# A change to a kernel

A Trainium2 kernel in raw Bass. Each change is traced through the code before it is run; then its result is given, and at the end why.

## The inputs

From the reference program:

~~~python
kernel_name = 'mk_xattn_ffn_d2_seqx_r4_b1fe95'
~~~

The reference program's inputs, by name, type and shape:

~~~text
x: float32 [4, 512, 256]
ctx_1024: float32 [4, 1024, 256]
mask_BxS2_bk0: bool [4, 1024]
L0_xattn_ln_x_g: float32 [256]
L0_xattn_ln_x_b: float32 [256]
L0_xattn_ln_l_g: float32 [256]
L0_xattn_ln_l_b: float32 [256]
L0_xattn_q_gamma: float32 [64]
L0_xattn_k_gamma: float32 [64]
L0_xattn_W_q: float32 [256, 256]
L0_xattn_W_kv: float32 [256, 512]
L0_xattn_W_out: float32 [256, 256]
L0_xattn_b_out: float32 [256]
L0_ffn_gate_w: float32 [16, 256]
L0_ffn_w_gate: float32 [16, 256, 128]
L0_ffn_w_up: float32 [16, 256, 128]
L0_ffn_w_down: float32 [16, 128, 256]
L0_ffn_ws_gate: float32 [256, 128]
L0_ffn_ws_up: float32 [256, 128]
L0_ffn_ws_down: float32 [128, 256]
L1_ffn_ln1_weight: float32 [256]
L1_ffn_ln1_bias: float32 [256]
L1_ffn_ln2_weight: float32 [256]
L1_ffn_ln2_bias: float32 [256]
L1_ffn_qkv_weight: float32 [384, 256]
L1_ffn_proj_weight: float32 [256, 256]
L1_ffn_router_weight: float32 [16, 256]
L1_ffn_moe_w1: float32 [16, 512, 256]
L1_ffn_moe_w2: float32 [16, 256, 512]
~~~

## The kernel

This version passes the check below. Parts that the changes do not touch are left out, as marked.

~~~python
from contextlib import ExitStack
import numpy as np
import concourse.bass as bass
from concourse import mybir
F32 = mybir.dt.float32
F32R = mybir.dt.float32r
F16 = mybir.dt.float16
I32 = mybir.dt.int32
U32 = mybir.dt.uint32
U8 = mybir.dt.uint8
ALU = mybir.AluOpType
ACT = mybir.ActivationFunctionType
AX = mybir.AxisListType
P = 128
B, S, D = 4, 512, 256
KC = D // P
TB = S // P
# ... lines 18 to 24 left out
E = 16
# ... lines 26 to 68 left out
    def wait_done(self, eng, key):
        eng.wait_ge(self.unit_done, self.done(key))
    def wait_evacuated(self, eng, key):
        eng.wait_ge(self.evacuated(key), self.unit[key] // self.n + 1)
def build(nc, a, out):
    ctx = ExitStack()
    with ctx:
# ... lines 76 to 83 left out
        before = sb("before", [P, P], F16)
# ... lines 85 to 142 left out
        hn = place(at, "hn", [P, 1, TB, D])
# ... lines 144 to 150 left out
        xnT = place(at, "xnT", [P, 2, KC, S])
        kstack = place(at, "kstack", [P, H0, KT0 * P], F32R)
        vals = place(at, "vals", [P, KT0, D])
        ksq = place(at, "ksq", [P, NPAIR, S])
# ... lines 155 to 160 left out
        qhi = place(at, "qhi", [P, H0, S], F32R)
        qlo = place(at, "qlo", [P, H0, S], F32R)
# ... lines 163 to 166 left out
        probs = place(at, "probs", [P, 3, 2, S])
        psums = place(at, "psums", [P, 2, 2 * S])
        rden = place(at, "rden", [P, S])
        attnT = place(at, "attnT", [P, NPAIR, S])
# ... lines 171 to 207 left out
        e_gu = place(at, "e_gu", [P, KC, E, 2 * M0])
        e_dn = place(at, "e_dn", [P, E, D])
# ... lines 210 to 218 left out
        h_rows = nc.dram_tensor("h_rows", (NT * P, D), F32).ap()
# ... lines 220 to 226 left out
        wb_loaded = sem("wb_loaded")
# ... lines 228 to 232 left out
        ln_applied = sem("ln_applied")
        bias_added = sem("bias_added")
        khi_ready = sem("khi_ready")
        rkey_ready = sem("rkey_ready")
        rq_ready = sem("rq_ready")
        qdup_ready = sem("qdup_ready")
        qhi_ready = sem("qhi_ready")
        exp_consts_ready = sem("exp_consts_ready")
        pv_done = sem("pv_done")
        psums_added = sem("psums_added")
        attn_evacuated = sem("attn_evacuated")
        x_updated = sem("x_updated")
        hn_stored = sem("hn_stored")
        picks_ready = sem("picks_ready")
        rrow_ready = sem("rrow_ready")
        rowhot_ready = sem("rowhot_ready")
        out_stored = sem("out_stored")
        e_loaded = sem("e_loaded")
        shared_mid = sem("shared_mid")
        shared_added = sem("shared_added")
        tilehot_ready = sem("tilehot_ready")
        eslot_ready = sem("eslot_ready")
        slots_ready = sem("slots_ready")
        gathered = [sem(f"gathered{i}") for i in range(NXG)]
        silu_ready = sem("silu_ready")
        y_stored = [sem(f"y_stored{i}") for i in range(3)]
        y_gathered = [sem(f"y_gathered{i}") for i in range(NYG)]
        combined = sem("combined")
        ctx_n_loaded = sem("ctx_n_loaded")
        ctx_t_loaded = sem("ctx_t_loaded")
        wd_loaded = sem("wd_loaded")
        cmax_ready = sem("cmax_ready")
        x2_done = sem("x2_done")
        att_diff = sem("att_diff")
        att_exp = sem("att_exp")
        att_done = sem("att_done")
        x3_done = sem("x3_done")
        l_stored = sem("l_stored")
        rl_diff = sem("rl_diff")
        rl_exp = sem("rl_exp")
        picks2_ready = sem("picks2_ready")
        places2_ready = sem("places2_ready")
        hots2_ready = sem("hots2_ready")
        slots2_ready = sem("slots2_ready")
        gathered2 = [sem(f"gathered2_{i}") for i in range(NXG)]
        w_loaded = [sem(f"w_loaded{i}") for i in range(NW)]
        y2_stored = [sem(f"y2_stored{i}") for i in range(3)]
        y2_gathered = [sem(f"y2_gathered{i}") for i in range(NYG)]
        finished = sem("finished")
        ring = BankRing(ring_psum, NRING, unit_done, evacuated)
        def col(name):
            i = COLS.index(name)
            return cols[:, i:i + 1]
        def row(name):
            o, n = ROWS[name]
            return rows[:, o:o + n]
        ln_order = [0, 1]
# ... lines 290 to 300 stand in the diff
            if i % B == 2 and i // B + 1 < TB:
                ln_order.append(("c", i // B + 1))
            if i % B == 1 and 5 <= i < 5 + NT:
                ln_order.append(("d", (i - 5) // B))
            if i % B == 2 and 10 <= i:
                ln_order.append(("l", (i - 10) // B))
        ln_at = {k: i for i, k in enumerate(ln_order)}
        def step(b, p, j):
            return (b * NPAIR + p) * KT0 + j
        def tile_of(n):
            return n % B * TB + n // B
        def add_shared(pool, t):
            ring.wait_evacuated(pool, ("sy", t))
            pool.tensor_tensor(x[:, t, :], x[:, t, :], ysb[:, t % 2, :], ALU.add).then_inc(shared_added, 1)
        block = ctx.enter_context(nc.Block())
        @block.tensor
        def _(pe):
            def transposes(g):
                pe.wait_ge(ln_applied, ln_at[g] + 1)
                for k in range(KC):
                    bank = ring.take(pe, ("xT", g, k))
                    for t in range(TB):
                        last = pe.transpose(bank[:, t * P:(t + 1) * P], xn[:, g % 2, t, k * P:(k + 1) * P], ident[:, :])
                    last.then_inc(unit_done, 1)
            def projections(g):
                project_keys(g)
                project_rows(g)
            def project_keys(g):
                for k in range(KC):
                    ring.wait_evacuated(pe, ("xT", g, k))
                for p in range(NPAIR):
                    bank = ring.take(pe, ("kT", g, p))
                    for k in range(KC):
                        last = pe.matmul(bank, wkv[:, k, p * P:(p + 1) * P], xnT[:, g % 2, k, :],
                                         start=(k == 0), stop=(k == KC - 1))
                    last.then_inc(unit_done, 1)
            def project_rows(g):
                if g % 3 == 0:
                    for i in range(2):
                        token_major(("q", g, i), g, i, wq[:, :, :])
                for i in range(2):
                    token_major(("v", g, i), g, i, wkv[:, :, D:2 * D])
            def token_major(key, g, i, w):
                bank = ring.take(pe, key)
                for t in range(2):
                    for k in range(KC):
                        last = pe.matmul(bank[:, t * D:(t + 1) * D],
                                         xnT[:, g % 2, k, (2 * i + t) * P:(2 * i + t + 1) * P], w[:, k, :],
                                         start=(k == 0), stop=(k == KC - 1))
                last.then_inc(unit_done, 1)
            def key_squares(g):
                bank = ring.take(pe, ("ss", g))
                for p in range(NPAIR):
                    pe.wait_ge(khi_ready, g * NPAIR + p + 1)
                    for t in range(TB):
# ... lines 356 to 384 left out
            def denominators(b, p):
                m = b * NPAIR + p
                pe.wait_ge(psums_added, KT0 * (m + 1))
                bank = ring.take(pe, ("den", b, p))
                for h in range(2):
                    last = pe.matmul(bank[h * DH0:(h + 1) * DH0, :], ones[:, 0:DH0], psums[:, m % 2, h * S:(h + 1) * S],
                                     start=True, stop=True, skip_group_check=True)
                last.then_inc(unit_done, 1)
            def out_projection(b):
                for i in range(2):
                    bank = ring.take(pe, ("wo", b, i))
                    pe.wait_ge(attn_evacuated, NPAIR * (b + 1))
                    for t in range(2):
                        for p in range(NPAIR):
                            last = pe.matmul(bank[:, t * D:(t + 1) * D], attnT[:, p, (2 * i + t) * P:(2 * i + t + 1) * P],
                                             wout[:, p, :], start=(p == 0), stop=(p == NPAIR - 1))
                    last.then_inc(unit_done, 1)
            def expert_norm_transposes(b):
                pe.wait_ge(ln_applied, ln_at["h", b] + 1)
                for k in range(KC):
                    bank = ring.take(pe, ("hT", b, k))
                    for t in range(TB):
                        last = pe.transpose(bank[:, t * P:(t + 1) * P], hn[:, 0, t, k * P:(k + 1) * P], ident[:, :])
                    last.then_inc(unit_done, 1)
            def router(b):
                for k in range(KC):
                    ring.wait_evacuated(pe, ("hT", b, k))
                bank = ring.take(pe, ("gate", b))
                for t in range(TB):
                    for k in range(KC):
                        last = pe.matmul(bank[:, t * E:(t + 1) * E], hT[:, k, (TB * b + t) * P:(TB * b + t + 1) * P],
                                         gate_w[:, k, :], start=(k == 0), stop=(k == KC - 1))
                last.then_inc(unit_done, 1)
            def ranks(b):
                pe.wait_ge(picks_ready, b + 1)
                bank = ring.take(pe, ("rank", b))
                n = TB * E
                pe.matmul(bank[:, 0:n], before[:, :], chosen[:, TB * b:TB * b + TB, :].rearrange("p t e -> p (t e)"),
                          start=True, stop=False)
                last = pe.matmul(bank[:, 0:n], ones16[:, :],
                                 earlier[:, TB * b:TB * b + TB, :].rearrange("p t e -> p (t e)"), start=False, stop=True)
                if b == B - 1:
                    last = pe.matmul(bank[:, n:n + E], ones16[:, :], earlier[:, NT, :], start=True, stop=True)
                last.then_inc(unit_done, 1)
            pe.wait_ge(consts_made, 1)
            transposes(0)
            pe.wait_ge(wa_loaded, 48)
            for b in range(B):
                g = 3 * b
                if b == 0:
                    project_keys(g)
                project_rows(g)
                if b == 0:
                    transposes(g + 1)
                transposes(g + 2)
                key_squares(g)
                projections(g + 1)
# ... lines 442 to 461 stand in the diff
                            ranks(b - 1)
                    weigh(b, p, KT0 - 2)
                    weigh(b, p, KT0 - 1)
                denominators(b, 1)
                if b + 1 < B:
                    transposes(g + 4)
                    project_keys(g + 3)
                out_projection(b)
            expert_norm_transposes(B - 1)
            router(B - 1)
            def shared_up(t):
                bank = ring.take(pe, ("sgu", t))
                for k in range(KC):
                    last = pe.matmul(bank[:, 0:2 * M0], hT[:, k, t * P:(t + 1) * P], sh_gu[:, k, :],
                                     start=(k == 0), stop=(k == KC - 1))
                last.then_inc(unit_done, 1)
            def shared_turn(t):
                pe.wait_ge(shared_mid, t + 1)
                bank = ring.take(pe, ("smT", t))
                pe.transpose(bank[:, 0:P], mid[:, t % 2, :], ident[:, :]).then_inc(unit_done, 1)
            def shared_down(t):
                ring.wait_evacuated(pe, ("smT", t))
                bank = ring.take(pe, ("sy", t))
                pe.matmul(bank[:, 0:D], midT[:, t % 2, :], sh_dn[:, :], start=True, stop=True).then_inc(unit_done, 1)
            for i in range(NT + 2):
                if i < NT:
                    shared_up(i)
                if i == 5:
                    ranks(B - 1)
                if 1 <= i <= NT:
                    shared_turn(i - 1)
                if i >= 2:
                    shared_down(i - 2)
            def slot_sources(key, n):
                bank = ring.take(pe, key)
                for t in range(NT):
                    for k in range(2):
                        last = pe.matmul(bank[:, 0:n], rowhot[:, t, k, :], tilehot[:, t, k, 0:n],
                                         start=(t == 0 and k == 0), stop=(t == NT - 1 and k == 1))
                last.then_inc(unit_done, 1)
            pe.wait_ge(rowhot_ready, B)
            pe.wait_ge(tilehot_ready, 1)
            slot_sources(("source", 0), NSLOT0)
            expert = {}
            def slot_turn(s):
                pe.wait_ge(gathered[s % NXG], 16 * (s // NXG + 1))
                bank = ring.take(pe, ("xgT", s))
                for k in range(KC):
                    last = pe.transpose(bank[:, k * P:(k + 1) * P], xg[:, s % NXG, k * P:(k + 1) * P], ident[:, :])
                last.then_inc(unit_done, 1)
                expert[s] = pe.value_load(eslot_i[0:1, s:s + 1], min_val=0, max_val=E - 1)
            def slot_up(s):
                ring.wait_evacuated(pe, ("xgT", s))
                bank = ring.take(pe, ("gu", s))
                for k in range(KC):
                    last = pe.matmul(bank[:, 0:2 * M0], xgT[:, s % 3, k * P:(k + 1) * P],
                                     e_gu[:, k, bass.ds(expert[s], 1), :], start=(k == 0), stop=(k == KC - 1))
# ... lines 519 to 523 left out
            def slot_down(s):
                ring.wait_evacuated(pe, ("mT", s))
                bank = ring.take(pe, ("y", s))
                pe.matmul(bank[:, 0:D], midT[:, s % 2, :], e_dn[:, bass.ds(expert[s], 1), :],
                          start=True, stop=True).then_inc(unit_done, 1)
            pe.wait_ge(eslot_ready, 1)
            pe.wait_ge(e_loaded, 32)
# ... lines 531 to 539 left out
            def turn_tokens(key, ln_key, src):
                pe.wait_ge(ln_applied, ln_at[ln_key] + 1)
# ... lines 542 to 632 left out
                if i % B == 3 and 11 <= i < 11 + NT:
                    router2((i - 11) // B)
            pe.wait_ge(picks2_ready, 1)
            bank = ring.take(pe, ("rank2", 0))
            pe.matmul(bank[:, 0:NT * E], before[:, :], chosen[:, :, :].rearrange("p t e -> p (t e)"), start=True, stop=False)
            pe.matmul(bank[:, 0:NT * E], ones16[:, :], earlier[:, 0:NT, :].rearrange("p t e -> p (t e)"),
                      start=False, stop=True).then_inc(unit_done, 1)
            pe.wait_ge(hots2_ready, 2)
            slot_sources(("source", 1), NSLOT1)
            def expert_turn(e):
                for k in range(KC):
                    bank = ring.take(pe, ("eT", e, k))
                    for r in range(RT1):
                        s, n = e * RT1 + r, min(P, CAP1 - r * P)
                        if k == 0:
                            pe.wait_ge(gathered2[s % NXG], 16 * (s // NXG + 1))
                        last = pe.transpose(bank[:, r * P:r * P + n], xg2[0:n, s % NXG, k * P:(k + 1) * P], ident[0:n, 0:n])
                    last.then_inc(unit_done, 1)
            def expert_up(e):
                for k in range(KC):
                    ring.wait_evacuated(pe, ("eT", e, k))
                pe.wait_ge(w_loaded[e % NW], 32 * (e // NW + 1))
                for f in range(FC1):
                    bank = ring.take(pe, ("h1", e, f))
                    for k in range(KC):
                        last = pe.matmul(bank[:, 0:CAP1], w1[:, e % NW, k, f * P:(f + 1) * P], eT[:, e % 2, k, :],
                                         start=(k == 0), stop=(k == KC - 1))
                    last.then_inc(unit_done, 1)
            def expert_down(e):
                for f in range(FC1):
                    ring.wait_evacuated(pe, ("h1", e, f))
                for r in range(RT1):
                    n = min(P, CAP1 - r * P)
                    bank = ring.take(pe, ("h2", e, r))
                    for f in range(FC1):
                        last = pe.matmul(bank[0:n, 0:D], h1[:, e % 2, f, r * P:r * P + n], w2[:, e % NW, f, :],
                                         start=(f == 0), stop=(f == FC1 - 1))
                    last.then_inc(unit_done, 1)
            expert_turn(0)
            for e in range(E):
                expert_up(e)
                if e + 1 < E:
                    expert_turn(e + 1)
                expert_down(e)
        @block.sync
        def _(sp):
            for b in range(B):
                sp.dma_start(x[:, TB * b:TB * b + TB, :], a["x"][b].rearrange("(t p) d -> p t d", p=P)).then_inc(x_loaded[b], 16)
                if b == 0:
                    sp.dma_start(cols[:, :], a["cols"]).then_inc(small_loaded, 16)
                    sp.dma_start(rows[:, :], a["rows"]).then_inc(small_loaded, 16)
                    sp.dma_start(mask8[:, :], a["mask"]).then_inc(small_loaded, 16)
            def load_ctx(c):
                if c >= 2:
                    g = (c - 2) // 2 * 3 + (c - 2) % 2 + 1
# ... lines 688 to 693 stand in the diff
            sp.dma_start(sh_gu[:, :, :], a["sh_gu"]).then_inc(wb_loaded, 16)
            sp.dma_start(sh_dn[:, :], a["sh_dn"]).then_inc(wb_loaded, 16)
            sp.dma_start(qkv_w[:, :, :], a["qkv_w"]).then_inc(wd_loaded, 16)
            sp.dma_start(proj_w[:, :, :], a["proj_w"]).then_inc(wd_loaded, 16)
            sp.dma_start(router_w[:, :, :], a["router_w"]).then_inc(wd_loaded, 16)
            for b in range(B):
# ... lines 700 to 711 stand in the diff
                if s % 2 == 0 and s // 2 < KC * B:
                    b, k = divmod(s // 2, KC)
                    sp.dma_start(ctx_t[:, k, b, :], a["ctxT"][:, k, b, :]).then_inc(ctx_t_loaded, 16)
                elif s % 2 == 0 and s // 2 < KC * B + 2 * B:
                    b, half = divmod(s // 2 - KC * B, 2)
                    sp.dma_start(ctx_n[:, b, half * 4:half * 4 + 4, :],
                                 a["ctx"][b, half * 512:half * 512 + 512, :].rearrange("(t p) d -> p t d", p=P)).then_inc(ctx_n_loaded, 16)
            def load_expert(e):
                if e == 0:
                    ring.wait_done(sp, ("co", NT - 1))
                if e >= NW:
                    ring.wait_done(sp, ("h2", e - NW, RT1 - 1))
                sp.dma_start(w1[:, e % NW, :, :], a["w1"][e]).then_inc(w_loaded[e % NW], 16)
                sp.dma_start(w2[:, e % NW, :, :], a["w2"][e]).then_inc(w_loaded[e % NW], 16)
            for c in range(TB):
                if c == TB - 1:
                    for e in range(NW):
                        load_expert(e)
                sp.wait_ge(ln_applied, ln_at["l", c] + 1)
                sp.dma_start(l_rows.rearrange("(s c p) d -> p s c d", s=B, c=TB)[:, :, c, :], l_n[:, :, :]).then_inc(l_stored, 16)
            for e in range(E):
                for r in range(RT1):
                    n, j = min(P, CAP1 - r * P), e * RT1 + r
                    ring.wait_evacuated(sp, ("h2", e, r))
                    sp.dma_start(y2_rows[e * CAP1 + r * P:e * CAP1 + r * P + n, :], y2[0:n, j % 3, :]).then_inc(y2_stored[j % 3], 16)
                if e + NW < E:
                    load_expert(e + NW)
            for t in range(NT):
                sp.wait_ge(finished, t + 1)
                sp.dma_start(out[t // TB, t % TB * P:(t % TB + 1) * P, :], x[:, t, :]).then_inc(out_stored, 16)
            sp.wait_ge(out_stored, 16 * NT)
        @block.gpsimd
        def _(pool):
            count = [0]
            def link(ins):
                count[0] += 1
                ins.then_inc(pool_step, 1)
                pool.wait_ge(pool_step, count[0])
            link(pool.memset(ident[:, :], 0.0))
            link(pool.affine_select(out=ident[:, :], in_=ident[:, :], compare_op=ALU.not_equal, fill=1.0, base=0,
                                    pattern=[[-1, P]], channel_multiplier=1))
            pool.memset(ones[:, :], 1.0)
            pool.memset(ones16[:, :], 1.0)
            pool.memset(zero16[:, :], 0.0)
            pool.memset(earlier[:, 0, :], 0.0)
            link(pool.memset(headsel[:, :], 1.0))
            link(pool.affine_select(out=headsel[:, 0:1], in_=headsel[:, 0:1], compare_op=ALU.is_gt, fill=0.0, base=DH0,
                                    pattern=[[0, 1]], channel_multiplier=-1))
            link(pool.affine_select(out=headsel[:, 1:2], in_=headsel[:, 1:2], compare_op=ALU.is_ge, fill=0.0, base=-DH0,
                                    pattern=[[0, 1]], channel_multiplier=1))
            link(pool.affine_select(out=before[:, :], in_=ones16[:, :], compare_op=ALU.is_gt, fill=0.0, base=0,
                                    pattern=[[1, P]], channel_multiplier=-1))
            pool.iota(iota[:, :], pattern=[[1, P]], base=0, channel_multiplier=0, allow_small_or_imprecise_dtypes=True)
            pool.iota(token_id[:, :], pattern=[[P, NT]], base=0, channel_multiplier=1, allow_small_or_imprecise_dtypes=True)
            pool.iota(thresholds[:, :], pattern=[[P, E]], base=0, channel_multiplier=0, allow_small_or_imprecise_dtypes=True).then_inc(consts_made, 1)
            def add_bias(b):
                pool.wait_ge(ln_applied, ln_at[3 * b] + 1)
# ... lines 769 to 790 left out
            for t in range(NT):
                ring.wait_evacuated(pool, ("sgu", t))
                if t == 0:
                    ring.wait_done(pool, ("wo", B - 1, 1))
# ... lines 795 to 802 left out
            pool.wait_ge(hn_stored, 16 * B)
            for s in range(NSLOT0):
                if s >= NXG:
                    ring.wait_done(pool, ("xgT", s - NXG))
                pool.indirect_dma_start(xg[:, s % NXG, :], None, h_rows,
# ... lines 808 to 846 left out
        def _(act):
# ... lines 848 to 858 left out
            def keys(g):
                b, gg = divmod(g, 3)
                for p in range(NPAIR):
# ... lines 862 to 868 left out
                    span = slice(gg * S, (gg + 1) * S)
# ... lines 870 to 874 left out
            def copies_part(key, dst, n):
                ring.wait_done(act, key)
                act.activation(dst, ring.bank(key)[:, 0:n], ACT.Copy).then_inc(ring.evacuated(key), 1)
            def values(g):
                b, gg = divmod(g, 3)
                if gg == 0 and b:
                    act.wait_ge(pv_done, step(b, 0, 0))
                for i in range(2):
                    copies(("v", g, i), vals[:, gg * TB + 2 * i:gg * TB + 2 * i + 2, :].rearrange("p t d -> p (t d)"))
            def queries(b):
                if b:
                    act.wait_ge(qdup_ready, 2 * b)
                for i in range(2):
                    copies(("q", 3 * b, i), qn[:, 2 * i:2 * i + 2, :].rearrange("p t d -> p (t d)"))
            def query_high(b):
                if b:
                    ring.wait_done(act, ("s", b - 1, NPAIR - 1, KT0 - 1, 1))
                for h in range(H0):
                    ring.wait_done(act, ("qT", b, h))
                    act.activation(qhi[:, h, :], ring.bank(("qT", b, h)), ACT.Copy, scale=gqk[:, :]).then_inc(qhi_ready, 1)
            def exps(b, p, j):
                n = step(b, p, j)
                if n >= 3:
                    act.wait_ge(pv_done, n - 2)
                    act.wait_ge(psums_added, n - 2)
                if p == 0 and j % TB == 0:
                    act.wait_ge(rkey_ready, 3 * b + j // TB + 1)
                for h in range(2):
                    key = ("s", b, p, j, h)
                    ring.wait_done(act, key)
                    act.activation(probs[:, n % 3, h, :], ring.bank(key), ACT.Exp,
                                   bias=lbias[:, :] if j < TB else mbias[:, b, j - TB:j - TB + 1],
                                   scale=rkey[:, b % 2, j, 2 * p + h:2 * p + h + 1]).then_inc(ring.evacuated(key), 1)
            def expert_norm_turned(b):
                for k in range(KC):
                    copies(("hT", b, k), hT[:, k, b * S:(b + 1) * S])
            def router_exp(b):
                key = ("gate", b)
                ring.wait_done(act, key)
                if b:
                    act.wait_ge(picks_ready, b)
                act.activation(rexp[:, :], ring.bank(key)[:, 0:TB * E], ACT.Exp, scale=-1.0).then_inc(ring.evacuated(key), 1)
            evac_turned(0)
            for b in range(B):
                g = 3 * b
                if b == 0:
                    keys(g)
                queries(b)
                values(g)
                if b == 0:
                    evac_turned(g + 1)
                    act.wait_ge(exp_consts_ready, 1)
                evac_turned(g + 2)
                keys(g + 1)
                values(g + 1)
# ... lines 930 to 944 stand in the diff
            expert_norm_turned(B - 1)
            router_exp(B - 1)
            for i in range(NT + 2):
                if i < NT:
                    key = ("sgu", i)
                    ring.wait_done(act, key)
                    if i >= 2:
                        act.wait_ge(shared_mid, i - 1)
                    act.activation(up[:, i % 2, :], ring.bank(key)[:, M0:2 * M0], ACT.Copy)
                    act.activation(silu[:, i % 2, :], ring.bank(key)[:, 0:M0], ACT.Silu).then_inc(ring.evacuated(key), 1)
                if 1 <= i <= NT:
                    t = i - 1
                    if t >= 2:
                        ring.wait_done(act, ("sy", t - 2))
                    copies_part(("smT", t), midT[:, t % 2, :], P)
                if i >= 2:
                    t = i - 2
                    if t >= 2:
                        act.wait_ge(shared_added, t - 1)
                    copies_part(("sy", t), ysb[:, t % 2, :], D)
            for i in range(NSLOT0 + 3):
                if 1 <= i <= NSLOT0:
                    s = i - 1
                    key = ("gu", s)
                    ring.wait_done(act, key)
                    if s >= 2:
                        ring.wait_evacuated(act, ("gu", s - 2))
                    act.activation(silu[:, s % 2, :], ring.bank(key)[:, 0:M0], ACT.Silu).then_inc(silu_ready, 1)
                if i >= 3:
                    s = i - 3
                    if s >= 3:
                        act.wait_ge(y_stored[s % 3], 16 * (s // 3))
                    if s == 0:
                        act.wait_ge(shared_added, NT)
                    copies_part(("y", s), ysb[:, s % 3, :], D)
            for k in range(KC):
                copies(("uT", 0, k), uT[:, k, :])
            for i in range(NSTEP):
                if i < NT:
                    if i >= 2:
                        ring.wait_done(act, ("cp", i - 2, 1))
                        if i >= 3:
                            act.wait_ge(x2_done, i - 2)
                    act.wait_ge(cmax_ready, i + 1)
                    for half in range(2):
                        key = ("cs", i, half)
                        act.activation(cprob[:, i % 2, half * 512:(half + 1) * 512], ring.bank(key), ACT.Exp,
                                       bias=cmax[:, i % 2, 3:4], scale=CSCALE,
                                       accum_out=csum[:, i % 3, half:half + 1]).then_inc(ring.evacuated(key), 1)
                if 1 <= i <= NT:
                    if i >= 3:
                        ring.wait_done(act, ("co", i - 3))
                    copies(("cp", i - 1, 0), cprobT[:, (i - 1) % 2, 0:512])
                c, phase = divmod(i, B)
                if phase == 3 and c + 1 < TB:
# ... lines 1000 to 1047 left out
        def _(dve):
# ... lines 1049 to 1066 left out
            def normalize(key):
                i = ln_at[key]
# ... lines 1069 to 1105 left out
                elif kind == "h":
                    dst = hn[:, 0, :, :]
                    if key[1]:
                        dve.wait_ge(hn_stored, 16 * key[1])
# ... lines 1110 to 1131 left out
                last.then_inc(ln_applied, 1)
# ... lines 1133 to 1140 left out
            def key_low(g):
                gg = g % 3
                span = slice(gg * S, (gg + 1) * S)
# ... lines 1144 to 1193 left out
            def normalize_attention(b, p):
# ... lines 1195 to 1200 left out
                if b and p == 0:
                    ring.wait_done(dve, ("wo", b - 1, 1))
                dve.tensor_tensor(attnT[:, p, :], acc_psum[:, m % 2, :], rden[:, :], ALU.mult).then_inc(attn_evacuated, 1)
            def add_attention(b):
                dve.wait_ge(bias_added, b + 1)
                for i in range(2):
                    key = ("wo", b, i)
# ... lines 1208 to 1210 left out
                for i in range(2):
                    ring.wait_evacuated(dve, ("wo", b, i))
# ... lines 1213 to 1235 left out
                link(last)
                link(dve.tensor_tensor(chosen[:, ts, :], pick[:, 0, ts, :], pick[:, 1, ts, :], ALU.add))
                for t in range(TB * b, TB * b + TB):
                    last = dve.tensor_tensor(earlier[:, t + 1, :], earlier[:, t, :], chosen[:, t, :], ALU.add)
                    if t < TB * b + TB - 1:
                        link(last)
                last.then_inc(picks_ready, 1)
            def place_choices(b):
                key = ("rank", b)
                ts = slice(TB * b, TB * b + TB)
                ring.wait_done(dve, key)
                counted = ring.bank(key)[:, 0:TB * E].rearrange("p (t e) -> p t e", e=E)
                for k in range(2):
                    tmp = ptmp[:, k * TB:(k + 1) * TB, :]
                    ins = dve.tensor_tensor(tmp, pick[:, k, ts, :], counted, ALU.mult)
                    if k == 1 and b < B - 1:
                        ins.then_inc(ring.evacuated(key), 1)
                        ring.wait_evacuated(dve, key)
                    else:
                        link(ins)
                    link(dve.tensor_reduce(rank[:, ts, k], tmp, AX.X, ALU.add))
                if b == B - 1:
                    dve.tensor_copy(etiles[:, 0, :], ring.bank(key)[:, TB * E:(TB + 1) * E]).then_inc(ring.evacuated(key), 1)
                link(dve.tensor_copy(rank_i[:, ts, :], rank[:, ts, :]))
                link(dve.tensor_scalar(part_i[:, ts, :], rank_i[:, ts, :], P - 1, None, ALU.bitwise_and))
                link(dve.tensor_copy(rrow[:, ts, :], part_i[:, ts, :]))
                link(dve.tensor_scalar(part_i[:, ts, :], rank_i[:, ts, :], P.bit_length() - 1, None, ALU.arith_shift_right))
                dve.tensor_copy(rtile[:, ts, :], part_i[:, ts, :]).then_inc(rrow_ready, 1)
            dve.wait_ge(small_loaded, 48)
            dve.wait_ge(consts_made, 1)
            normalize(0)
            evac_turned(0)
            normalize(1)
            link(dve.tensor_tensor(gqk[:, :], col("gamma_q"), col("gamma_k"), ALU.mult))
            link(dve.tensor_scalar(gqk[:, :], gqk[:, :], DH0 ** -0.5, None, ALU.mult))
            link(dve.tensor_tensor(gbound[:, 0:DH0], row("gamma_q"), row("gamma_k"), ALU.mult))
            link(dve.tensor_reduce(gbound[:, DH0:DH0 + 1], gbound[:, 0:DH0], AX.X, ALU.max, apply_absolute_value=True))
            link(dve.tensor_scalar(gbound[:, DH0 + 1:DH0 + 2], gbound[:, DH0:DH0 + 1], -(DH0 ** 0.5), 80.0, ALU.mult, ALU.add))
            link(dve.tensor_scalar(lbias[:, :], gbound[:, DH0 + 1:DH0 + 2], 0.0, None, ALU.min))
            flat = mbias[:, :, :].rearrange("p b t -> p (b t)")
            link(dve.tensor_scalar(flat, mask8[:, :].bitcast(U8), BIG, -BIG, ALU.mult, ALU.add))
            dve.tensor_scalar(flat, flat, lbias[:, 0:1], None, ALU.add).then_inc(exp_consts_ready, 1)
            for b in range(B):
                g = 3 * b
                normalize(g + 2)
                if b == 0:
                    key_low(g)
                query_norms(b)
                if b == 0:
                    evac_turned(g + 1)
                evac_turned(g + 2)
                key_sums(g)
                key_low(g + 1)
                query_low(b)
                key_sums(g + 1)
                if b + 1 < B:
# ... lines 1292 to 1313 stand in the diff
                    evac_turned(g + 4)
                    key_low(g + 3)
                add_attention(b)
            normalize(("h", B - 1))
            choose(B - 1)
            place_choices(B - 1)
            link(dve.tensor_tensor(ecmp[:, 0:E, :], bc(etiles[:, 0, :], 2, E), bc(thresholds[:, :], 1, E), ALU.is_gt))
            link(dve.tensor_reduce(etiles[:, 1, :], ecmp[:, 0:E, :], AX.X, ALU.add))
            link(dve.tensor_tensor_scan(etiles[:, 2, :], etiles[:, 1, :], zero16[:, :], 0.0, ALU.add, ALU.add))
            link(dve.tensor_tensor(etiles[:, 0, :], etiles[:, 2, :], etiles[:, 1, :], ALU.subtract))
            for k in range(2):
                link(dve.tensor_tensor(ptmp[:, :, :], pick[:, k, :, :], bc(etiles[:, 0, :], 1, NT), ALU.mult))
                link(dve.tensor_reduce(dest_f[:, :, k], ptmp[:, :, :], AX.X, ALU.add))
            link(dve.tensor_tensor(rtile[:, :, :], rtile[:, :, :], dest_f[:, :, :], ALU.add))
            ins = dve.tensor_scalar(dest_f[:, :, :], rtile[:, :, :], float(P), None, ALU.mult)
            link(ins)
            row_b = B - 1
            for t in range(TB * row_b, NT):
                for k in range(2):
                    last = dve.tensor_scalar(rowhot[:, t, k, :], iota[:, :], rrow[:, t, k:k + 1], None, ALU.is_equal)
            last.then_inc(rowhot_ready, 1)
            for t in range(NT):
                for k in range(2):
                    last = dve.tensor_scalar(tilehot[:, t, k, 0:NSLOT0], iota[:, 0:NSLOT0], rtile[:, t, k:k + 1],
                                             token_id[:, t:t + 1], ALU.is_equal, ALU.mult)
            last.then_inc(tilehot_ready, 1)
            link(dve.tensor_tensor(ecmp[:, 0:NSLOT0, :], bc(etiles[:, 2, :], 1, NSLOT0), bc(iota[:, 0:NSLOT0], 2, E), ALU.is_le))
            link(dve.tensor_reduce(eslot[:, 0:NSLOT0], ecmp[:, 0:NSLOT0, :], AX.X, ALU.add))
            dve.tensor_scalar(eslot_i[:, 0:NSLOT0], eslot[:, 0:NSLOT0], float(E - 1), None, ALU.min).then_inc(eslot_ready, 1)
            dve.tensor_tensor(slot_u[:, :, :], dest_f[:, :, :], rrow[:, :, :], ALU.add)
            ring.wait_done(dve, ("source", 0))
            dve.tensor_copy(source[:, 0:NSLOT0], ring.bank(("source", 0))[:, 0:NSLOT0]).then_inc(ring.evacuated(("source", 0)), 1)
            ring.wait_evacuated(dve, ("source", 0))
            link_to = dve.tensor_copy(eslot[:, 0:1], eslot_i[:, 0:1])
            link_to.then_inc(slots_ready, 1)
            def copy_out(key, dst, n):
                ring.wait_done(dve, key)
                dve.tensor_copy(dst, ring.bank(key)[:, 0:n]).then_inc(ring.evacuated(key), 1)
            for i in range(NSLOT0 + 3):
                if i < NSLOT0:
                    if i >= 3:
                        ring.wait_done(dve, ("gu", i - 3))
                    copy_out(("xgT", i), xgT[:, i % 3, :], D)
                if 1 <= i <= NSLOT0:
                    s = i - 1
                    key = ("gu", s)
                    dve.wait_ge(silu_ready, s + 1)
                    if s >= 2:
                        ring.wait_done(dve, ("mT", s - 2))
                    dve.tensor_tensor(mid[:, s % 2, :], silu[:, s % 2, :], ring.bank(key)[:, M0:2 * M0],
                                      ALU.mult).then_inc(ring.evacuated(key), 1)
                if 2 <= i <= NSLOT0 + 1:
                    s = i - 2
                    if s >= 2:
                        ring.wait_done(dve, ("y", s - 2))
                    copy_out(("mT", s), midT[:, s % 2, :], P)
# ... lines 1370 to 1380 left out
            normalize(("c", 0))
# ... lines 1382 to 1440 left out
            def start_hidden(c):
                i = ln_at["d", c]
                if c >= 2:
                    dve.wait_ge(ln_applied, ln_at["l", c - 2] + 1)
# ... lines 1445 to 1448 left out
            def add_hidden(c):
                dve.wait_ge(ln_applied, ln_at["d", c] + 1)
# ... lines 1451 to 1485 left out
            for i in range(NSTEP):
# ... lines 1487 to 1497 left out
                if phase == 2 and c + 1 < TB:
# ... lines 1499 to 1501 left out
                    normalize(("c", c + 1))
                if phase == 1 and 0 <= c - 1 < TB:
                    normalize(("d", c - 1))
# ... lines 1505 to 1509 left out
                if phase == 2 and 0 <= c - 2 < TB:
                    normalize(("l", c - 2))
# ... lines 1512 to 1575 left out
def lay_out(inputs):
# ... lines 1577 to 1589 left out
    return {
# ... lines 1591 to 1602 left out
        "e_gu": np.ascontiguousarray(gu.reshape(E, KC, P, 2 * M0).transpose(2, 1, 0, 3)),
        "e_dn": np.ascontiguousarray(wd.transpose(1, 0, 2)),
# ... lines 1605 to 1610 left out
def kernel(**inputs):
# ... lines 1612 to 1616 left out
    out = nc.dram_tensor("out", (B, S, D), F32, kind="ExternalOutput").ap()
# ... lines 1618 to 1620 left out
~~~

## The check

Each version is built for the chip and then run in the instruction-level simulator with its race detector on. The run must end, and the outputs must be finite and agree with the reference within bounds. A version can fail by a data race, a semaphore race, a deadlock, NaN or inf, wrong values, a read of memory that it has not written, or a refusal by the build. The simulator fills memory that was never written with NaN and refuses most reads of bytes that still belong to an earlier tile.

## Change 1, to the kernel above

~~~diff
--- before.py
+++ after.py
@@ -290,11 +290,9 @@
         for b in range(B):
             ln_order.append(3 * b + 2)
             if b + 1 < B:
-                ln_order.append(3 * b + 3)
+                ln_order += [3 * b + 3, 3 * b + 4]
             if b:
                 ln_order.append(("h", b - 1))
-            if b + 1 < B:
-                ln_order.append(3 * b + 4)
         ln_order.append(("h", B - 1))
         ln_order.append(("c", 0))
         for i in range(NSTEP):
@@ -442,20 +440,20 @@
                 query_transposes(b)
                 key_squares(g + 1)
                 projections(g + 2)
-                if b:
-                    if b == 1:
-                        pe.wait_ge(wb_loaded, 48)
-                    expert_norm_transposes(b - 1)
                 if b + 1 < B:
                     transposes(g + 3)
                 key_squares(g + 2)
-                if b:
-                    router(b - 1)
                 for p in range(NPAIR):
                     for j in range(KT0):
                         scores(b, p, j)
                         if j >= 2:
                             weigh(b, p, j - 2)
+                        if j == 2 and p == 0 and b:
+                            if b == 1:
+                                pe.wait_ge(wb_loaded, 48)
+                            expert_norm_transposes(b - 1)
+                        if j == 5 and p == 0 and b:
+                            router(b - 1)
                         if j == 3 and p == 1:
                             denominators(b, 0)
                         if j == 6 and p == 1 and b:
@@ -688,6 +686,9 @@
                     sp.wait_ge(ln_applied, ln_at[g] + 1)
                 sp.dma_start(ctx_in[:, c % 2, :, :],
                              a["ctx"][c // 2, (c % 2) * S:(c % 2 + 1) * S, :].rearrange("(t p) d -> p t d", p=P)).then_inc(ctx_loaded[c % 2], 16)
+            def store_normalized(b):
+                sp.wait_ge(ln_applied, ln_at["h", b] + 1)
+                sp.dma_start(h_rows[b * S:(b + 1) * S, :].rearrange("(t p) d -> p t d", p=P), hn[:, 0, :, :]).then_inc(hn_stored, 16)
             load_ctx(0)
             load_ctx(1)
             sp.dma_start(gate_w[:, :, :], a["gate_w"]).then_inc(wb_loaded, 16)
@@ -700,12 +701,12 @@
                 if b + 1 < B:
                     load_ctx(2 * b + 2)
                     load_ctx(2 * b + 3)
-                sp.wait_ge(ln_applied, ln_at["h", b] + 1)
-                sp.dma_start(h_rows[b * S:(b + 1) * S, :].rearrange("(t p) d -> p t d", p=P), hn[:, 0, :, :]).then_inc(hn_stored, 16)
-                if b == B - 1:
-                    ring.wait_done(sp, ("wo", B - 1, 1))
-                    sp.dma_start(e_gu[:, :, :, :], a["e_gu"]).then_inc(e_loaded, 16)
-                    sp.dma_start(e_dn[:, :, :], a["e_dn"]).then_inc(e_loaded, 16)
+                if b:
+                    store_normalized(b - 1)
+            store_normalized(B - 1)
+            ring.wait_done(sp, ("wo", B - 1, 1))
+            sp.dma_start(e_gu[:, :, :, :], a["e_gu"]).then_inc(e_loaded, 16)
+            sp.dma_start(e_dn[:, :, :], a["e_dn"]).then_inc(e_loaded, 16)
             for s in range(NSLOT0):
                 ring.wait_evacuated(sp, ("y", s))
                 sp.dma_start(y_rows[s * P:(s + 1) * P, :], ysb[:, s % 3, :]).then_inc(y_stored[s % 3], 16)
@@ -930,15 +931,15 @@
                 query_high(b)
                 keys(g + 2)
                 values(g + 2)
-                if b:
-                    expert_norm_turned(b - 1)
                 if b + 1 < B:
                     evac_turned(g + 3)
-                if b:
-                    router_exp(b - 1)
                 for p in range(NPAIR):
                     for j in range(KT0):
                         exps(b, p, j)
+                        if j == 2 and p == 0 and b:
+                            expert_norm_turned(b - 1)
+                        if j == 5 and p == 0 and b:
+                            router_exp(b - 1)
                 if b + 1 < B:
                     evac_turned(g + 4)
                     keys(g + 3)
@@ -1292,22 +1293,22 @@
                     normalize(g + 3)
                 key_low(g + 2)
                 key_norms(g, 2)
-                if b:
-                    normalize(("h", b - 1))
                 if b + 1 < B:
                     evac_turned(g + 3)
                 key_sums(g + 2)
                 key_norms(g + 2, 1)
                 if b + 1 < B:
                     normalize(g + 4)
+                if b:
+                    normalize(("h", b - 1))
                 for p in range(NPAIR):
                     for j in range(KT0):
                         add_probs(b, p, j)
                         if j == 4 and p == 1:
                             normalize_attention(b, 0)
-                        if j == 1 and p == 0 and b:
+                        if j == 7 and p == 0 and b:
                             choose(b - 1)
-                        if j == 7 and p == 1 and b:
+                        if j == 8 and p == 1 and b:
                             place_choices(b - 1)
                 normalize_attention(b, 1)
                 if b + 1 < B:
~~~

### Trace

1. The hunks in order.
   - `ln_order`: the order of the `ln_applied` counts; `("h", b-1)` moves behind `3b+4`.
   - PE: `expert_norm_transposes(b-1)` moves to p=0, j=2 and `router(b-1)` to p=0, j=5. The first three `wb_loaded` DMAs are awaited there. Ring banks "hT" and "gate" are renumbered.
   - SP: helper `store_normalized` (hn to h_rows, `hn_stored`).
   - SP loop: the store of b-1 follows the context loads of trip b; the last store and the `e_gu`/`e_dn` loads leave the loop.
   - ACT: `expert_norm_turned(b-1)` after `exps(b,0,2)`, `router_exp(b-1)` after `exps(b,0,5)`; hT and rexp.
   - DVE: `normalize(("h", b-1))` after `normalize(g + 4)`; `choose(b-1)` at p=0, j=7; `place_choices(b-1)` at p=1, j=8.

2. Does the LN table match the DVE issue order? The list runs 0,1, then b=0: 2,3,4; b=1: 5,6,7,h0; b=2: 8,9,10,h1; b=3: 11,h2; then h3. DVE issues `normalize(g + 2)`, `normalize(g + 3)`, `normalize(g + 4)`, `normalize(("h", b - 1))`. For b=1 that is 5,6,7,h0, and for b=3 it is 11,h2. Each `last.then_inc(ln_applied, 1)` therefore raises the count its key names: h0 is index 8, so its wait is 9.

3. Can SP starve DVE of context? Loads 0 and 1 are free. In trip b=0, load 2 waits for group 1 and load 3 for group 2. In b=1, load 4 waits for group 4 and load 5 for group 5, then `store_normalized(0)` waits for h0 (9). h0 stands behind group 7, which reads context c=4, already issued. In b=2, load 6 waits for group 7, load 7 for group 8, then store 1 waits for h1, behind group 10, whose context is c=6. In b=3 only store 2 runs, then store 3. No load that an h norm depends on stands behind its own store. With the old SP order, store 1 would have waited in trip 1 for h1 before load 6 was issued; moving the store by one trip removes that.

4. hn reuse. The writer waits `dve.wait_ge(hn_stored, 16 * key[1])`. For h1 this is 16, from store 0, which sits behind load 5 (group 5, earlier than h0). For h2 it is 32, from store 1, behind load 7 (group 8). Both can be met. Stores are serial: store 1 is issued only after h1, which waited for store 0, so 16 and 32 cannot be filled by another DMA's early increments. The other reader is PE: hT(0) transposes finish before gate(0), and DVE `choose(0)` in batch 1 consumes the result of gate(0). h1 comes in batch 2, after that. For h3, `choose(2)` in batch 3 does the same.

5. Does PE at j=2 wait in a cycle? `pe.wait_ge(ln_applied, ln_at["h", b] + 1)` needs DVE to pass `evac_turned(g + 3)`, `key_sums(g + 2)`, `key_norms(g + 2, 1)` and `normalize(g + 4)`. PE issued `transposes(g + 3)` and `key_squares(g + 2)` before the loop, and the parity of xn that group g+4 overwrites was read by `transposes(g + 2)`, earlier still. DVE needs nothing from the attention loop here, because the norm precedes `add_probs`.

6. Can ACT reach exps j=2 without the new `add_probs`? Let n0 = step(b,0,0). `act.wait_ge(psums_added, n - 2)` asks n0-2, n0-1, n0 for j=0,1,2. Count n0 means all steps of the previous batch, done in its DVE loop. `pv_done` n0 means the previous batch's weighs. So ACT gets to `expert_norm_turned` with no wait on the present batch's `add_probs` or `weigh`. At j=3 it needs n0+1: `weigh(b,0,0)` was issued by PE at j=2 before the hT transposes, and `add_probs(b,0,0)` follows the norm on DVE.

7. Ring order around hT. PE takes s0,s0,s1,s1,s2,s2,hT0,hT1,s3; ACT evacuates s0..s2, then hT0,hT1, then s3. The orders agree, so each take waits on something ACT reaches first. The preceding "ss" unit is released by DVE before its norm, and the xT(g+3) units by the two `evac_turned` calls, before the loops. Does this depend on NRING? Not here, since evacuation follows take order.

8. Gate. PE issues it after scores(5) and weigh(3); `ring.wait_evacuated(pe, ("hT", b, k))` was met by ACT at j=2. ACT meets exps(5) with `pv_done` n0+3, which weigh(2) at PE's j=4 supplies, and `psums_added` n0+3 from DVE j=0..2. Then `router_exp(b-1)` waits for gate, already issued with no need for exps(6). Its `act.wait_ge(picks_ready, b)`, with parameter b-1, refers to choose(b-2), done a batch before. Takes and evacuations stay in order.

9. choose. DVE's j=7 add needs exps(7), which follows router_exp on ACT, so rexp is present. exps(8) and later need only adds up to step 5 and 6, then 7; the add of 7 precedes choose on DVE. exps(10) needs the add of 7 and exps(11) the add of 8, which waits for choose; choose needs only rexp. No cycle.

10. ranks and place_choices. The unchanged `if j == 6 and p == 1 and b:` calls `ranks(b - 1)`, with `picks_ready` b set at DVE p=0, j=7. Does the move of place_choices from j=7 to j=8 starve the ring? Let the rank unit be r. PE then takes r+1,r+2 at j=7, r+3,r+4 at j=8, r+5,r+6 at j=9. DVE frees r after `add_probs(b,1,8)`, which needs scores(8), units r+3 and r+4. A ring of 5 or more banks lets those be taken; a ring of 4 would block on r+4. NRING's line is left out. The accumulators use `acc_psum[:, m % 2, :]` with 512 fp32, two banks, and the Trainium skill's PSUM page gives eight banks, so up to six remain. With six, r+6 at j=9 is the first to wait for r, and scores(8) is already issued; exps(8) needs weigh(5), at PE's j=7. Closed for six.

11. Data between choose and ranks. `chosen` and `earlier` of b-1 are next touched by choose(b), which writes its own tiles, and only after gate(b), later than rank(b-1). The shared `ptmp` is used by DVE alone in place_choices, with links. The rank bank's `evacuated` wait in `ring.wait_evacuated(dve, key)` counts unit//n+1 on one bank, and PE's take orders the previous user.

12. wb_loaded and tail. The wait for 48 precedes the first hT transpose and hence `router(0)`, which reads `gate_w`. It covers all three DMAs. `ring.wait_done(sp, ("wo", B - 1, 1))` and the two `e_` loads keep their place after store 3. The pool's `hn_stored` 16*B counts four stores: b-1 = 0,1,2 and B-1.

13. Does hn overlay a loop buffer? `hn` is placed before `xnT`, `kstack` and the rest by the same `place`; the lines setting `at` are left out. The old order already had the hn store in flight during the attention loops with nothing joining it, so the new lifetime meets the same buffers. x rows of b-1 are written by `add_attention(b-1)` before the norm and are not written in batch b.

14. Weighing. The orders of DVE, SP, ACT and PE agree at each moved call. The riskiest access is the later release of the rank bank, closed by scores(8) being only r+4 in a six-bank ring; the next is h_rows/hn, closed by `dve.wait_ge(hn_stored, 16 * key[1])`. The forecast is a pass, with the doubt lying in the left-out NRING and normalize lines.

Verdict before the run: it passes the check (chance of passing: 86 in 100).

### Result

The version passed the check.

## Why change 1 passed

A near version deadlocked:

~~~text
DeadlockException: Deadlock detected!
simulate(): machine quiescent with 27 timeline(s) still parked — deadlock:
  core 0 I-5375: parked on SemWait { wait: SyncWait { sync_type: semaphore, id: 119, ant_name: Some("ln_applied"), wait_mode: sem_ge_imm, wait_value: Some(9), wait_reg: None }, receive_overhead_ns: 0 }
  core 0 I-5723: parked on SemWait { wait: SyncWait { sync_type: semaphore, id: 133, ant_name: Some("rrow_ready"), wait_mode: sem_ge_imm, wait_value: Some(1), wait_reg: None }, receive_overhead_ns: 35 }
[cut]
~~~

From that version to this one:

~~~diff
--- before.py
+++ after.py
@@ -687,4 +687,7 @@
                 sp.dma_start(ctx_in[:, c % 2, :, :],
                              a["ctx"][c // 2, (c % 2) * S:(c % 2 + 1) * S, :].rearrange("(t p) d -> p t d", p=P)).then_inc(ctx_loaded[c % 2], 16)
+            def store_normalized(b):
+                sp.wait_ge(ln_applied, ln_at["h", b] + 1)
+                sp.dma_start(h_rows[b * S:(b + 1) * S, :].rearrange("(t p) d -> p t d", p=P), hn[:, 0, :, :]).then_inc(hn_stored, 16)
             load_ctx(0)
             load_ctx(1)
@@ -699,10 +702,10 @@
                     load_ctx(2 * b + 2)
                     load_ctx(2 * b + 3)
-                sp.wait_ge(ln_applied, ln_at["h", b] + 1)
-                sp.dma_start(h_rows[b * S:(b + 1) * S, :].rearrange("(t p) d -> p t d", p=P), hn[:, 0, :, :]).then_inc(hn_stored, 16)
-                if b == B - 1:
-                    ring.wait_done(sp, ("wo", B - 1, 1))
-                    sp.dma_start(e_gu[:, :, :, :], a["e_gu"]).then_inc(e_loaded, 16)
-                    sp.dma_start(e_dn[:, :, :], a["e_dn"]).then_inc(e_loaded, 16)
+                if b:
+                    store_normalized(b - 1)
+            store_normalized(B - 1)
+            ring.wait_done(sp, ("wo", B - 1, 1))
+            sp.dma_start(e_gu[:, :, :, :], a["e_gu"]).then_inc(e_loaded, 16)
+            sp.dma_start(e_dn[:, :, :], a["e_dn"]).then_inc(e_loaded, 16)
             for s in range(NSLOT0):
                 ring.wait_evacuated(sp, ("y", s))
~~~

The weak point is SP's in-order stream. With the new `ln_order`, 0, 1, 2, 3, 4, 5, 6, 7 precede `("h", 0)`, so its index is 8 and its wait is 9. On DVE, `normalize(("h", b - 1))` now follows `normalize(g + 4)`. For b=1 that is group 7, whose context is c=4.

The near version put `sp.wait_ge(ln_applied, ln_at["h", b] + 1)` in trip b itself. In trip 0, SP therefore waited for 9 before `load_ctx(4)`, which it issues only in trip 1. Group 7 could not be normalized without that load, so the count stayed short of 9. The message shows `ln_applied` parked at 9. The other wait, `rrow_ready` at 1, is likely downstream: `place_choices(0)` raises it, and DVE was likely stopped before it.

In the passing version, `if b:` with `store_normalized(b - 1)` puts the wait for 9 after loads 4 and 5, the wait for h1 after loads 6 and 7, and h2 in trip 3. Each store then stands behind every context load that its norm needs. `dve.wait_ge(hn_stored, 16 * key[1])` still protects `hn` from being overwritten.

The deciding rule comes from the code: SP meets its waits in program order, so a wait may not precede the load that its producer needs.

On a chip. No chip run of this version is shown, and a pass in the simulator leaves that open.

The trace in hindsight. The forecast was right. Step 3 decided it: it checked the loads against the stores and found the order that the near run proves necessary.

One clause there is false: with the old SP order "store 1 would have waited in trip 1 for h1 before load 6". SP would already stop in trip 0 at store 0, waiting for 9 with load 4 not issued.

Step 11 says `ptmp` is used "in place_choices"; DVE also writes it in the tail after the batch loop, which does no harm.

Step 10 rested on the left-out NRING and on two accumulator banks, and step 13 on the left-out placement. The pass shows that this build runs, but does not show the ring's size. Step 14 ranked the rank bank as riskiest, above the SP order.

To carry over. When a normalization moves later on one engine, check every in-order queue that waits for it: the wait must stand after all loads needed by the work now ahead of that normalization.
